# A change to a kernel

A Trainium2 kernel in raw Bass for eight cores. Each change is traced through the code before it is run; then its result is given, and at the end why.

## The inputs

From the reference program:

~~~python
kernel_name = 'mk_adj_preln_d1_adj_r2_b5b278'
_drawn_inputs = setup_inputs
def setup_inputs(seed: int=0):
    np.random.seed(seed)
    _w = jnp.asarray
    def _rec_inputs():
        import jax
        import jax.numpy as jnp
        _gk = jax.random.key(seed)
        x = -0.0001538 + 1 * jax.random.normal(jax.random.fold_in(_gk, 1), (8, 1024, 384), jnp.float32)
        _a = jax.random.bernoulli(jax.random.fold_in(_gk, 2), 0.00195312, (8, 1024, 1024))
        _af = _a.astype(jnp.float32)
        _af = _af * jax.random.uniform(jax.random.fold_in(_gk, 3), (8, 1024, 1024), jnp.float32, 0.05, 0.999992)
        adj = _af
        return (x, adj)
    x, adj = _rec_inputs()
    def _L0_gnn_setup():
        import jax, jax.numpy as jnp
        import numpy as np
        B, N, D, H = (8, 512, 384, 12)
        HD = D // H
        def _split_heads(x):
            b, n, _ = x.shape
            return x.reshape(b, n, H, HD).transpose(0, 2, 1, 3)
        key = jax.random.key(seed)
        ks = jax.random.split(key, 10)
        input_graph = jax.random.normal(ks[0], (B, N, D), dtype=jnp.float32)
        u = jax.random.uniform(ks[1], (B, N, N), dtype=jnp.float32)
        keep = jax.random.uniform(ks[2], (B, N, N)) < 0.15
        adj = jnp.where(keep, u, 0.0)
        s = 1.0 / np.sqrt(D)
        Wq = jax.random.normal(ks[3], (D, D), dtype=jnp.float32) * s
        bq = jnp.zeros((D,), dtype=jnp.float32)
        Wk = jax.random.normal(ks[4], (D, D), dtype=jnp.float32) * s
        bk = jnp.zeros((D,), dtype=jnp.float32)
        Wv = jax.random.normal(ks[5], (D, D), dtype=jnp.float32) * s
        bv = jnp.zeros((D,), dtype=jnp.float32)
        beta = jnp.asarray(0.1, dtype=jnp.float32)
        return {'input_graph': input_graph, 'adj': adj, 'Wq': Wq, 'bq': bq, 'Wk': Wk, 'bk': bk, 'Wv': Wv, 'bv': bv, 'beta': beta}
    _L0_gnn_all = _L0_gnn_setup()
    _L0_gnn_in = {k: v for k, v in _L0_gnn_all.items() if k in ('Wq', 'bq', 'Wk', 'bk', 'Wv', 'bv', 'beta')}
    del _L0_gnn_all
    return {'x': x, 'adj': adj, 'L0_gnn_Wq': _L0_gnn_in['Wq'], 'L0_gnn_bq': _L0_gnn_in['bq'], 'L0_gnn_Wk': _L0_gnn_in['Wk'], 'L0_gnn_bk': _L0_gnn_in['bk'], 'L0_gnn_Wv': _L0_gnn_in['Wv'], 'L0_gnn_bv': _L0_gnn_in['bv'], 'L0_gnn_beta': _L0_gnn_in['beta']}
def setup_inputs(seed=0):
    import zlib
    import numpy as np
    out = dict(_drawn_inputs(seed))
    spreads = {'L0_gnn_bq': (0.0, 0.776), 'L0_gnn_bk': (0.0, 0.8), 'L0_gnn_bv': (0.0, 0.1)}
    factors = {}
    for name, (base, spread) in spreads.items():
        noise = np.random.default_rng([zlib.crc32(name.encode()), seed]).standard_normal(out[name].shape)
        drawn = base * np.exp(spread * noise) if base else spread * noise
        out[name] = jnp.asarray(drawn.astype(out[name].dtype))
    for name, factor in factors.items():
        out[name] = (out[name] * factor).astype(out[name].dtype)
    return out
~~~

## The kernel

This version passes the check below.

~~~python
import math
from contextlib import ExitStack
import concourse.bass as bass
from concourse import mybir
B, N, D, H = 8, 1024, 384, 12
HD = D // H
P = 128
NT = N // P
KC = D // P
GH = P // HD
NG = H // GH
CW = 512
NHALF = N // CW
TPH = CW // P
EPS = 1e-5
SCALE = 1.0 / math.sqrt(HD)
MASKED = 9.0e15
BIG = 3.0e38
TERMS = ((0, 0), (1, 0), (0, 1))
SK = len(TERMS) * HD
PAIR = 2
PAIRS = NT // PAIR
S_SLOTS = 2
P_SLOTS = 4
T_SLOTS = 2 * GH
UNITS = H * NT
PAIR_UNITS = PAIR * H
GROUP_UNITS = PAIR * GH
GROUPS = UNITS // GROUP_UNITS
BLOCKS = 2 * KC * NHALF
K_BLOCKS = KC * NHALF
INVERT_AT, WEIGH_AT, MOVE_AT, TURN_AT, DIVIDE_AT = 3, 2, 10, 11, 13
STEPS = UNITS + DIVIDE_AT
K0, K1, Q0, Q1 = range(4)
BLOCK_ORDER = ((K0, 0), (Q0, 0), (K0, 1), (K1, 0), (Q0, 1), (K1, 1), (K0, 2), (K1, 2), (Q0, 2),
               (Q1, 0), (Q1, 1), (Q1, 2))
FIRST_OF_HALF1 = BLOCK_ORDER.index((K1, 0))
TURN_DURING = BLOCK_ORDER.index((K0, 1))
W_PIECES = ((0, 1), (1, KC))
ADD_FROM = (0, 1, 2, 4, 5, GROUPS - 1)
WEIGH_TOGETHER = 2
LATE_V = 2
EARLY_BLOCKS = BLOCKS - KC
LATE_BLOCKS_FROM = 1
STD_TILES = ((0, 2), (2, TPH), (TPH, NT))
WARM_UP = 12
WARM_AFTER = (0, 4, 0, 1)
X_TILES = ((0, 1), (1, 2), (2, 3), (3, TPH), (TPH, 6), (6, NT))
DMA = 16
STACKED = DMA * len(TERMS)
DVE_HALVES = 3
DVE_MASKS = 2
def piece(c):
    return 0 if c == 0 else 1
def unit(u):
    pair, r = divmod(u, PAIR_UNITS)
    return PAIR * pair + r % PAIR, r // PAIR, r % PAIR
def gnn_layer_kernel(nc, x, adj, Wq, bq, Wk, bk, Wv, bv, beta, out):
    fp32, f32r = mybir.dt.float32, mybir.dt.float32r
    ALU, ACT = mybir.AluOpType, mybir.ActivationFunctionType
    x_t = x.rearrange("(t p) d -> p t d", p=P)
    ctx = ExitStack()
    with ctx:
        def sb(name, shape, where=ctx):
            return where.enter_context(nc.sbuf_tensor(name, shape, fp32))
        def bank(name, banks=1):
            return ctx.enter_context(nc.psum_tensor(name, [P, banks, CW], fp32))
        def sem(name):
            return ctx.enter_context(nc.semaphore(name))
        ident = sb("ident", [P, P])
        b_k, nbq = (sb(n, [P, KC]) for n in ("b_k", "nbq"))
        b_rows = sb("b_rows", [2 * KC, P])
        b_v = sb("b_v", [P, D])
        nbeta = sb("nbeta", [P, 1])
        stats = sb("stats", [P, NT, 6])
        mv = sb("mv", [P, NT, 2])
        veps, rstd, expo = (sb(n, [P, NT]) for n in ("veps", "rstd", "expo"))
        v = sb("v", [P, NT, D])
        adj_t = sb("adj_t", [P, N])
        mask = [sb(f"mask{i}", [P, N]) for i in range(2 * PAIR)]
        adj_early = mask[DVE_MASKS:2 * DVE_MASKS]
        nmax = [sb(f"nmax{i}", [P, PAIR, H]) for i in range(2)]
        rsum = [sb(f"rsum{i}", [P, PAIR, H]) for i in range(2)]
        rinv = [sb(f"rinv{i}", [P, PAIR, GH]) for i in range(2)]
        oT = [sb(f"oT{i}", [P, PAIR, P]) for i in range(2)]
        o_sb = [sb(f"o_sb{i}", [P, PAIR, P]) for i in range(2)]
        x_res = sb("x_res", [P, PAIR, D])
        xb = sb("xb", [P, NT, D])
        ks = sb("ks", [SK, H, N])
        with ExitStack() as early:
            w_raw = [sb(f"w_raw{i}", [P, KC, D], early) for i in range(3)]
        qs = sb("qs", [SK, H, CW])
        with ExitStack() as early:
            wk = sb("wk", [P, 2, KC, D], early)
            k_stage = [sb("k_stage0", [P, 2, N], early)]
            hT0 = sb("hT0", [P, 2, KC, TPH, P], early)
            wv = sb("wv", [P, 2, KC, D], early)
            k_stage += [sb("k_stage1", [P, 2, N], early)]
            sb("unused", [P, CW], early)
            hT1 = sb("hT1", [P, 2, KC, TPH, P], early)
            wq = sb("wq", [P, 2, KC, D], early)
            k_stage += [sb("k_stage2", [P, 2, N], early)]
        q_stage = xb[:].rearrange("p t d -> p (t d)").rearrange("p (c s n) -> p c s n", s=2, c=KC)
        with ExitStack() as units:
            prob = [sb(f"prob{i}", [P, N], units) for i in range(P_SLOTS)]
            pT = [sb(f"pT{i}", [P, NT, PAIR, P], units) for i in range(T_SLOTS)]
        pT = pT[:4] + pT[-1:] + pT[4:-1]
        def stage(s, c, part):
            return k_stage[c][:, part, CW * s:CW * (s + 1)] if s < Q0 else q_stage[:, c, part]
        def h_half(part, i, half):
            return (hT0, hT1)[half][:, part, i]
        def h_tile(part, t):
            return (hT0, hT1)[t // TPH][:, part, :, t % TPH]
        ps_s = bank("ps_s", 2 * S_SLOTS)
        ps_t = [bank(f"ps_t{i}") for i in range(2)]
        ps_o = [bank(f"ps_o{i}") for i in range(2)]
        ps_h = (*ps_t, *ps_o)
        ps_v = ps_o
        def kq_bank(m):
            return ps_s[:, m % 4] if m < EARLY_BLOCKS else ps_o[m % 2][:, 0]
        x_ld = [sem(f"x_ld{i}") for i in range(len(X_TILES))]
        wk_ld, wq_ld = ([sem(f"{n}_ld{i}") for i in range(len(W_PIECES))] for n in ("wk", "wq"))
        wv_ld = sem("wv_ld")
        b_ld, bv_ld, beta_ld = sem("b_ld"), sem("bv_ld"), sem("beta_ld")
        b_mm, b_moved = sem("b_mm"), sem("b_moved")
        c_set = sem("c_set")
        c_neg = sem("c_neg")
        bn_done = sem("bn_done")
        mv_done = sem("mv_done")
        ve_done = sem("ve_done")
        rstd_done = sem("rstd_done")
        xn_done = sem("xn_done")
        ht_mm = sem("ht_mm")
        h_hi, h_lo = sem("h_hi"), sem("h_lo")
        wk_hi, wk_lo = sem("wk_hi"), sem("wk_lo")
        wq_hi, wq_lo = sem("wq_hi"), sem("wq_lo")
        wv_hi, wv_lo = sem("wv_hi"), sem("wv_lo")
        kq_mm = sem("kq_mm")
        kq_hi, kq_lo = sem("kq_hi"), sem("kq_lo")
        st_k = [[sem(f"st_k{c}{j}") for j in range(GH)] for c in range(KC)]
        st_q0 = [[sem(f"st_q0{c}{j}") for j in range(GH)] for c in range(KC)]
        st_q1 = [sem(f"st_q1{j}") for j in range(GH)]
        v_mm, v_ev = sem("v_mm"), sem("v_ev")
        v_copied, v_biased = sem("v_copied"), sem("v_biased")
        kq_full, late_lo = sem("kq_full"), sem("late_lo")
        adj_early_ld, adj_ld = sem("adj_early_ld"), sem("adj_ld")
        m_set = sem("m_set")
        m_part = sem("m_part")
        m_done = sem("m_done")
        qk_done = sem("qk_done")
        max_done = sem("max_done")
        exp_done = sem("exp_done")
        t_done = [sem(f"t_done{i}") for i in range(2)]
        pt_moved = [sem(f"pt_moved{i}") for i in range(2)]
        pv_done = sem("pv_done")
        o_moved = sem("o_moved")
        ot_done = sem("ot_done")
        ri_done = sem("ri_done")
        o_done = sem("o_done")
        res_done = sem("res_done")
        last_res_done = sem("last_res_done")
        xr_ld = sem("xr_ld")
        out_st = sem("out_st")
        def due(step, after):
            n, r = divmod(step - after + 1, GROUP_UNITS)
            return n - 1 if r == 0 and 1 <= n <= GROUPS else None
        def late_term(step):
            i, n = divmod(step - LATE_BLOCKS_FROM, len(TERMS))
            return (EARLY_BLOCKS + i, n) if 0 <= i < BLOCKS - EARLY_BLOCKS else None
        def late_block(step):
            term = late_term(step - 1)
            return term[0] if term is not None and term[1] == len(TERMS) - 1 else None
        def moves_half0(u):
            return "act" if u == UNITS - 1 else "dve"
        def moves_half1(u):
            return "act" if u < UNITS - DVE_HALVES else "dve"
        block = ctx.enter_context(nc.Block())
        def stack_q0(queue, c, j):
            for g, (_, b) in enumerate(TERMS):
                queue.dma_start(qs[HD * g:HD * (g + 1), GH * c + j, :],
                                stage(Q0, c, b)[HD * j:HD * (j + 1)]).then_inc(st_q0[c][j], DMA)
        @block.sync
        def _(sp):
            def load_x(i):
                tiles = slice(*X_TILES[i])
                sp.dma_start(xb[:, tiles, :], x_t[:, tiles, :]).then_inc(x_ld[i], DMA)
            def load_w(i, src, ld, n):
                cols = slice(P * W_PIECES[n][0], P * W_PIECES[n][1])
                sp.dma_start(w_raw[i][:, :, cols], src.rearrange("(c p) n -> p c n", p=P)[:, :, cols]).then_inc(ld, DMA)
            for i in range(4):
                load_x(i)
            load_w(0, Wk, wk_ld[0], 0)
            load_w(1, Wq, wq_ld[0], 0)
            for i, src in enumerate((bk, bq)):
                sp.dma_start(b_rows[KC * i:KC * (i + 1), :], src.rearrange("(c p) -> c p", p=P)).then_inc(b_ld, DMA)
            load_x(4)
            load_x(5)
            load_w(0, Wk, wk_ld[1], 1)
            load_w(1, Wq, wq_ld[1], 1)
            sp.dma_start(w_raw[2][:], Wv.rearrange("(c p) n -> p c n", p=P)).then_inc(wv_ld, DMA)
            sp.dma_start(nbeta[:], beta.rearrange("(o n) -> o n", o=1).to_broadcast([P, 1])).then_inc(beta_ld, DMA)
            for t in range(DVE_MASKS):
                sp.dma_start(adj_early[t][:], adj[P * t:P * (t + 1), :]).then_inc(adj_early_ld, DMA)
            sp.dma_start(b_v[:], bv.rearrange("(o n) -> o n", o=1).to_broadcast([P, D])).then_inc(bv_ld, DMA)
            def stack_k(c, j):
                for g, (a, _) in enumerate(TERMS):
                    sp.dma_start(ks[HD * g:HD * (g + 1), GH * c + j, :],
                                 k_stage[c][HD * j:HD * (j + 1), a]).then_inc(st_k[c][j], DMA)
            for c in range(KC):
                sp.wait_ge(kq_lo, BLOCK_ORDER.index((K1, c)) + 1)
                for j in range(GH):
                    stack_k(c, j)
            sp.wait_ge(kq_lo, BLOCK_ORDER.index((Q0, KC - 1)) + 1)
            for j in range(GH):
                stack_q0(sp, KC - 1, j)
            def stack_q1(j):
                for g, (_, b) in enumerate(TERMS):
                    sp.dma_start(qs[HD * g:HD * (g + 1), j::GH, :],
                                 q_stage[HD * j:HD * (j + 1), :, b]).then_inc(st_q1[j], DMA)
            def rows(a, pair):
                return a[PAIR * P * pair:PAIR * P * (pair + 1), :].rearrange("(s p) d -> p s d", p=P)
            for pair in range(PAIRS):
                if pair >= 1:
                    sp.wait_ge(out_st, DMA * pair)
                sp.dma_start(x_res[:], rows(x, pair)).then_inc(xr_ld, DMA)
                if pair == 1:
                    for j in range(GH):
                        sp.wait_ge(qk_done, PAIR_UNITS * pair + PAIR * (H - GH + j + 1))
                        if j == 0:
                            sp.wait_ge(late_lo, KC)
                        stack_q1(j)
                if pair == PAIRS - 1:
                    sp.wait_ge(res_done, GROUPS - 1)
                    sp.dma_start(rows(out, pair)[:, :, 0:D - P], x_res[:, :, 0:D - P]).then_inc(out_st, DMA)
                    sp.wait_ge(last_res_done, 1)
                    sp.dma_start(rows(out, pair)[:, :, D - P:D], x_res[:, :, D - P:D]).then_inc(out_st, DMA)
                else:
                    sp.wait_ge(res_done, NG * (pair + 1))
                    sp.dma_start(rows(out, pair), x_res[:]).then_inc(out_st, DMA)
            sp.wait_ge(out_st, DMA * (PAIRS + 1))
        @block.gpsimd
        def _(pool):
            nc.gpsimd.memset(ident[:], 0.0).then_inc(c_set, 1)
            nc.gpsimd.memset(expo[:], -0.5).then_inc(c_set, 1)
            pool.wait_ge(c_set, 2)
            nc.gpsimd.affine_select(out=ident[:], in_=ident[:], compare_op=ALU.not_equal, fill=1.0, base=0,
                                    pattern=[[-1, P]], channel_multiplier=1).then_inc(c_set, 1)
            def load_adj(t):
                pool.dma_start(adj_t[:], adj[P * t:P * (t + 1), :]).then_inc(adj_ld, DMA)
            def invert_std(i):
                part = slice(*STD_TILES[i])
                pool.wait_ge(ve_done, i + 1)
                nc.gpsimd.tensor_tensor(rstd[:, part], veps[:, part], expo[:, part], ALU.pow).then_inc(rstd_done, 1)
            invert_std(0)
            invert_std(1)
            for c in range(KC):
                if c == 1:
                    invert_std(2)
                pool.wait_ge(wk_hi, piece(c) + 1)
                cols = slice(P * c, P * (c + 1))
                nc.gpsimd.tensor_tensor(wk[:, 1, :, cols].bitcast(f32r), w_raw[0][:, :, cols], wk[:, 0, :, cols],
                                        ALU.subtract).then_inc(wk_lo, 1)
            load_adj(DVE_MASKS)
            for c in range(KC - 1):
                pool.wait_ge(kq_lo, BLOCK_ORDER.index((Q0, c)) + 1)
                if c == 0:
                    pool.wait_ge(wk_lo, KC)
                    pool.wait_ge(wq_lo, len(W_PIECES))
                else:
                    pool.wait_ge(wv_lo, 1)
                for j in range(GH):
                    stack_q0(pool, c, j)
            def add_x(n):
                pair, g = divmod(n, NG)
                pool.wait_ge(o_done, n + 1)
                pool.wait_ge(xr_ld, DMA * (pair + 1))
                cols = x_res[:, :, P * g:P * (g + 1)]
                nc.gpsimd.tensor_tensor(cols, o_sb[n % 2][:], cols, ALU.add).then_inc(res_done, 1)
            def finish_late():
                pool.wait_ge(bv_ld, DMA)
                for t in range(NT - LATE_V, NT):
                    pool.wait_ge(v_copied, t - (NT - LATE_V) + 1)
                    nc.gpsimd.tensor_tensor(v[:, t, :], v[:, t, :], b_v[:], ALU.add).then_inc(v_biased, 1)
                for m in range(EARLY_BLOCKS, BLOCKS):
                    s, c = BLOCK_ORDER[m]
                    pool.wait_ge(kq_full, m - EARLY_BLOCKS + 1)
                    low = stage(s, c, 1)
                    nc.gpsimd.tensor_tensor(low.bitcast(f32r), low, stage(s, c, 0), ALU.subtract).then_inc(late_lo, 1)
            pool.wait_ge(m_done, DVE_MASKS)
            for t in range(DVE_MASKS, NT):
                m = mask[t % (2 * PAIR)]
                pool.wait_ge(adj_ld, DMA * (t - DVE_MASKS + 1))
                if t >= 2 * PAIR:
                    pool.wait_ge(max_done, PAIR_UNITS * (t // PAIR - 1))
                nc.gpsimd.tensor_scalar(m[:], adj_t[:], 0.0, MASKED, ALU.is_le, ALU.mult).then_inc(m_part, 1)
                nc.gpsimd.tensor_scalar(adj_t[:], adj_t[:], nbeta[:, 0:1], None, ALU.mult).then_inc(m_part, 1)
                pool.wait_ge(m_part, 2 * (t - DVE_MASKS) + 2)
                nc.gpsimd.tensor_tensor(m[:], m[:], adj_t[:], ALU.add).then_inc(m_done, 1)
                if t + 1 < NT:
                    pool.wait_ge(m_done, t + 1)
                    load_adj(t + 1)
                if t == DVE_MASKS:
                    finish_late()
                if t + 1 >= 2 * PAIR:
                    for n in range(ADD_FROM[t + 1 - 2 * PAIR], ADD_FROM[t + 2 - 2 * PAIR]):
                        add_x(n)
        @block.scalar
        def _(act):
            def split_wk(n):
                cols = slice(P * W_PIECES[n][0], P * W_PIECES[n][1])
                act.wait_ge(wk_ld[n], DMA)
                nc.scalar.copy(wk[:, 0, :, cols].bitcast(f32r), w_raw[0][:, :, cols]).then_inc(wk_hi, 1)
            def split_wq(n):
                cols = slice(P * W_PIECES[n][0], P * W_PIECES[n][1])
                act.wait_ge(wq_ld[n], DMA)
                nc.scalar.activation(wq[:, 0, :, cols].bitcast(f32r), w_raw[1][:, :, cols], ACT.Copy,
                                     scale=-SCALE).then_inc(wq_hi, 1)
            def split_h(t):
                act.wait_ge(ht_mm, t + 1)
                nc.scalar.activation(h_tile(0, t).bitcast(f32r),
                                     ps_h[t % 4][:, 0, 0:D].rearrange("p (c n) -> p c n", c=KC),
                                     ACT.Relu).then_inc(h_hi, 1)
            def stage_high(m):
                s, c = BLOCK_ORDER[m]
                act.wait_ge(kq_mm, m + 1)
                if m == 0:
                    act.wait_ge(b_moved, 2)
                if s == Q1:
                    for j in range(GH):
                        act.wait_ge(st_q0[c][j], STACKED)
                nc.scalar.activation(stage(s, c, 0).bitcast(f32r), kq_bank(m), ACT.Identity,
                                     bias=(b_k if s < Q0 else nbq)[:, c:c + 1]).then_inc(kq_hi, 1)
            split_h(0)
            split_h(1)
            split_wk(0)
            split_h(2)
            split_h(3)
            split_wq(0)
            split_wk(1)
            stage_high(0)
            split_wq(1)
            stage_high(1)
            for t in range(TPH, NT):
                split_h(t)
            stage_high(2)
            act.wait_ge(wv_ld, DMA)
            nc.scalar.copy(wv[:, 0].bitcast(f32r), w_raw[2][:]).then_inc(wv_hi, 1)
            for m in range(3, EARLY_BLOCKS):
                stage_high(m)
            def stage_full(m):
                s, c = BLOCK_ORDER[m]
                nc.scalar.activation(stage(s, c, 1), kq_bank(m), ACT.Identity,
                                     bias=nbq[:, c:c + 1]).then_inc(kq_full, 1)
            def copy_v(t):
                act.wait_ge(v_mm, t + 1)
                nc.scalar.copy(v[:, t, :], ps_v[t % 2][:, 0, 0:D]).then_inc(v_copied, 1)
            def exponentials(u):
                t, h, s = unit(u)
                pair = t // PAIR
                act.wait_ge(max_done, u + 1)
                if u % PAIR_UNITS == 0 and pair >= 2:
                    act.wait_ge(ri_done, NG * (pair - 1))
                p = prob[u % P_SLOTS]
                nc.scalar.activation(p[:], p[:], ACT.Exp, bias=nmax[pair % 2][:, s, h:h + 1], scale=-1.0,
                                     accum_out=rsum[pair % 2][:, s, h:h + 1]).then_inc(exp_done, 1)
            def move_pt(u, half):
                act.wait_ge(t_done[half], u + 1)
                if u >= 2 * GROUP_UNITS:
                    act.wait_ge(pv_done, u // GROUP_UNITS - 1)
                if u in (4, 8):
                    for j in range(GH):
                        act.wait_ge(st_k[u // 4][j], STACKED)
                nc.scalar.copy(pT[u // PAIR % T_SLOTS][:, TPH * half:TPH * (half + 1), u % PAIR],
                               ps_t[half][:, 0].rearrange("p (k n) -> p k n", k=TPH)).then_inc(pt_moved[half], 1)
            def move_o(n):
                act.wait_ge(pv_done, n + 1)
                if n >= 2:
                    act.wait_ge(ot_done, n - 1)
                nc.scalar.copy(oT[n % 2][:], ps_o[n % 2][:, 0, 0:PAIR * P].rearrange("p (s n) -> p s n", s=PAIR)).then_inc(o_moved, 1)
            for step in range(STEPS):
                if step < UNITS:
                    exponentials(step)
                n = due(step, MOVE_AT)
                if n is not None:
                    move_o(n)
                if 0 <= step - 2 < UNITS and moves_half1(step - 2) == "act":
                    move_pt(step - 2, 1)
                if 0 <= step - 1 < UNITS and moves_half0(step - 1) == "act":
                    move_pt(step - 1, 0)
                if step < LATE_V:
                    copy_v(NT - LATE_V + step)
                m = late_block(step)
                if m is not None:
                    stage_high(m)
                    stage_full(m)
        @block.vector
        def _(dve):
            def statistics(t):
                for i, (first, _) in enumerate(X_TILES):
                    if t == first:
                        dve.wait_ge(x_ld[i], DMA)
                nc.vector.bn_stats(stats[:, t, :], xb[:, t, :]).then_inc(bn_done, 1)
            def moments(i):
                tiles, part = range(*STD_TILES[i]), slice(*STD_TILES[i])
                for t in tiles:
                    dve.wait_ge(bn_done, t + 1)
                    nc.vector.bn_aggr(mv[:, t, :], stats[:, t, :]).then_inc(mv_done, 1)
                dve.wait_ge(mv_done, part.stop)
                nc.vector.tensor_scalar(veps[:, part], mv[:, part, 1], EPS, None, ALU.add).then_inc(ve_done, 1)
            def normalise(t):
                for i, (first, _) in enumerate(STD_TILES):
                    if t == first:
                        dve.wait_ge(rstd_done, i + 1)
                nc.vector.tensor_scalar(xb[:, t, :], xb[:, t, :], mv[:, t, 0:1], rstd[:, t:t + 1],
                                        ALU.subtract, ALU.mult).then_inc(xn_done, 1)
            def split_h(t):
                dve.wait_ge(h_hi, t + 1)
                nc.vector.scalar_tensor_tensor(h_tile(1, t).bitcast(f32r),
                                               ps_h[t % 4][:, 0, 0:D].rearrange("p (c n) -> p c n", c=KC), 0.0,
                                               h_tile(0, t), ALU.max, ALU.subtract).then_inc(h_lo, 1)
            def stage_low(m):
                s, c = BLOCK_ORDER[m]
                dve.wait_ge(kq_hi, m + 1)
                nc.vector.scalar_tensor_tensor(stage(s, c, 1).bitcast(f32r), kq_bank(m),
                                               (b_k if s < Q0 else nbq)[:, c:c + 1], stage(s, c, 0),
                                               ALU.add, ALU.subtract).then_inc(kq_lo, 1)
            def split_wq(n):
                cols = slice(P * W_PIECES[n][0], P * W_PIECES[n][1])
                dve.wait_ge(wq_hi, n + 1)
                nc.vector.scalar_tensor_tensor(wq[:, 1, :, cols].bitcast(f32r), w_raw[1][:, :, cols], -SCALE,
                                               wq[:, 0, :, cols], ALU.mult, ALU.subtract).then_inc(wq_lo, 1)
            def move_v(t):
                dve.wait_ge(v_mm, t + 1)
                nc.vector.tensor_tensor(v[:, t, :], ps_v[t % 2][:, 0, 0:D], b_v[:], ALU.add).then_inc(v_ev, 1)
            def make_mask(t):
                if t == 0:
                    dve.wait_ge(adj_early_ld, DMA * DVE_MASKS)
                nc.vector.tensor_scalar(mask[t][:], adj_early[t][:], 0.0, MASKED, ALU.is_le, ALU.mult).then_inc(m_set, 1)
                dve.wait_ge(m_set, t + 1)
                nc.vector.scalar_tensor_tensor(mask[t][:], adj_early[t][:], nbeta[:, 0:1], mask[t][:],
                                               ALU.mult, ALU.add).then_inc(m_done, 1)
            for i in range(2):
                for t in range(*STD_TILES[i]):
                    statistics(t)
                moments(i)
                if i == 0:
                    normalise(0)
                    normalise(1)
            split_h(0)
            split_h(1)
            normalise(2)
            normalise(3)
            statistics(4)
            statistics(5)
            split_h(2)
            split_h(3)
            statistics(6)
            statistics(7)
            moments(2)
            split_wq(0)
            dve.wait_ge(b_mm, 1)
            nc.vector.tensor_copy(b_k[:], ps_s[:, 3, 0:KC]).then_inc(b_moved, 1)
            nc.vector.tensor_scalar(nbq[:], ps_s[:, 3, KC:2 * KC], -SCALE, None, ALU.mult).then_inc(b_moved, 1)
            for t in range(TPH, NT):
                normalise(t)
            stage_low(0)
            split_wq(1)
            stage_low(1)
            for t in range(TPH, NT):
                split_h(t)
            stage_low(2)
            dve.wait_ge(wv_hi, 1)
            nc.vector.tensor_tensor(wv[:, 1].bitcast(f32r), w_raw[2][:], wv[:, 0], ALU.subtract).then_inc(wv_lo, 1)
            stage_low(3)
            dve.wait_ge(beta_ld, DMA)
            nc.vector.tensor_scalar(nbeta[:], nbeta[:], -1.0, None, ALU.mult).then_inc(c_neg, 1)
            dve.wait_ge(c_neg, 1)
            for m in range(4, EARLY_BLOCKS):
                stage_low(m)
                if m - 4 < DVE_MASKS:
                    make_mask(m - 4)
            dve.wait_ge(bv_ld, DMA)
            for t in range(NT - LATE_V):
                move_v(t)
            def masked_max(u):
                t, h, s = unit(u)
                dve.wait_ge(qk_done, u + 1)
                if u >= P_SLOTS:
                    dve.wait_ge(t_done[1], u - P_SLOTS + 1)
                if h == 0:
                    dve.wait_ge(m_done, t + 1)
                b = 2 * (u % S_SLOTS)
                nc.vector.tensor_tensor_reduce(
                    out=prob[u % P_SLOTS][:], in0=ps_s[:, b:b + 2, :],
                    in1=mask[t % (2 * PAIR)][:].rearrange("p (a n) -> p a n", a=2), scale=1.0, scalar=BIG,
                    op0=ALU.add, op1=ALU.min, accum_out=nmax[t // PAIR % 2][:, s, h:h + 1]).then_inc(max_done, 1)
            def move_pt(u, half):
                dve.wait_ge(t_done[half], u + 1)
                if u >= 2 * GROUP_UNITS:
                    dve.wait_ge(pv_done, u // GROUP_UNITS - 1)
                if u in (4, 8):
                    for j in range(GH):
                        dve.wait_ge(st_k[u // 4][j], STACKED)
                nc.vector.tensor_copy(pT[u // PAIR % T_SLOTS][:, TPH * half:TPH * (half + 1), u % PAIR],
                                      ps_t[half][:, 0].rearrange("p (k n) -> p k n", k=TPH)).then_inc(pt_moved[half], 1)
            def invert_sums(n):
                pair, g = divmod(n, NG)
                dve.wait_ge(exp_done, GROUP_UNITS * (n + 1))
                if n >= 2:
                    dve.wait_ge(o_done, n - 1)
                nc.vector.reciprocal(rinv[n % 2][:], rsum[pair % 2][:, :, GH * g:GH * (g + 1)]).then_inc(ri_done, 1)
            def divide(n):
                dve.wait_ge(ri_done, n + 1)
                dve.wait_ge(ot_done, n + 1)
                if n >= 2:
                    dve.wait_ge(res_done, n - 1)
                nc.vector.tensor_tensor(o_sb[n % 2][:].rearrange("p s (h d) -> p (s h) d", h=GH),
                                        ps_o[n % 2][:, 0, 0:PAIR * P].rearrange("p (h d) -> p h d", d=HD),
                                        rinv[n % 2][:].rearrange("p s h -> p (s h)").unsqueeze(2).to_broadcast([P, PAIR * GH, HD]),
                                        ALU.mult).then_inc(o_done, 1)
            def add_x(n):
                pair, g = divmod(n, NG)
                dve.wait_ge(o_done, n + 1)
                dve.wait_ge(xr_ld, DMA * (pair + 1))
                cols = x_res[:, :, P * g:P * (g + 1)]
                nc.vector.tensor_tensor(cols, o_sb[n % 2][:], cols, ALU.add).then_inc(last_res_done, 1)
            for step in range(STEPS):
                if step < UNITS:
                    masked_max(step)
                u = step - 2
                if 0 <= u < UNITS and moves_half0(u) == "dve":
                    move_pt(u, 0)
                if 0 <= u < UNITS and moves_half1(u) == "dve":
                    move_pt(u, 1)
                n = due(step, INVERT_AT)
                if n is not None:
                    invert_sums(n)
                n = due(step, DIVIDE_AT)
                if n is not None:
                    divide(n)
                    if n == GROUPS - 1:
                        add_x(n)
        @block.tensor
        def _(pe):
            pe.wait_ge(c_set, 3)
            def warm(times):
                for _ in range(times):
                    nc.tensor.matmul(ps_s[:, 0, 0:P], ident[:], ident[:], start=True, stop=True)
            def turn_h(t):
                pe.wait_ge(xn_done, t + 1)
                if t >= 4:
                    pe.wait_ge(h_lo, t - 3)
                for c in range(KC):
                    last = nc.tensor.transpose(ps_h[t % 4][:, 0, P * c:P * (c + 1)],
                                               xb[:, t, P * c:P * (c + 1)], ident[:])
                last.then_inc(ht_mm, 1)
            def project_kq(m, n):
                s, c = BLOCK_ORDER[m]
                half, w = s % 2, (wk if s < Q0 else wq)
                a, b = TERMS[n]
                if n == 0:
                    if m == EARLY_BLOCKS:
                        pe.wait_ge(v_copied, LATE_V)
                    elif m == BLOCKS - 1:
                        pe.wait_ge(kq_full, 1)
                    elif 4 <= m < EARLY_BLOCKS:
                        pe.wait_ge(kq_lo, m - 3)
                    if m == 3:
                        pe.wait_ge(b_moved, 2)
                if m in (0, FIRST_OF_HALF1):
                    pe.wait_ge(h_lo if b else h_hi, TPH * (half + 1))
                if s == K0:
                    pe.wait_ge(wk_lo if a else wk_hi, c + 1 if a else piece(c) + 1)
                if s == Q0:
                    pe.wait_ge(wq_lo if a else wq_hi, piece(c) + 1)
                for i in range(KC):
                    last = nc.tensor.matmul(kq_bank(m), w[:, a, i, P * c:P * (c + 1)].bitcast(f32r),
                                            h_half(b, i, half).bitcast(f32r),
                                            start=(n == i == 0), stop=(n == len(TERMS) - 1 and i == KC - 1))
                if n == len(TERMS) - 1:
                    last.then_inc(kq_mm, 1)
            def turn_biases():
                pe.wait_ge(b_ld, 2 * DMA)
                nc.tensor.transpose(ps_s[:, 3, 0:2 * KC], b_rows[:], ident[0:2 * KC, 0:2 * KC]).then_inc(b_mm, 1)
            def project_v(t):
                if t == 0:
                    pe.wait_ge(wv_lo, 1)
                if t >= 2:
                    pe.wait_ge(v_ev, t - 1)
                for n, (a, b) in enumerate(TERMS):
                    for i in range(KC):
                        last = nc.tensor.matmul(ps_v[t % 2][:, 0, 0:D], h_tile(a, t)[:, i].bitcast(f32r),
                                                wv[:, b, i].bitcast(f32r),
                                                start=(n == i == 0), stop=(n == len(TERMS) - 1 and i == KC - 1))
                last.then_inc(v_mm, 1)
            def scores(u):
                t, h, s = unit(u)
                if u == 0:
                    for j in range(GH):
                        pe.wait_ge(st_k[0][j], STACKED)
                if t == 0:
                    pe.wait_ge(st_k[h // GH][h % GH], STACKED)
                    pe.wait_ge(st_q0[h // GH][h % GH], STACKED)
                if t == TPH and h < GH:
                    pe.wait_ge(st_q1[h], STACKED)
                if u == 0:
                    pe.wait_ge(kq_lo, EARLY_BLOCKS)
                if u >= S_SLOTS:
                    pe.wait_ge(max_done, u - S_SLOTS + 1)
                for k in range(NHALF):
                    last = nc.tensor.matmul(ps_s[:, 2 * (u % S_SLOTS) + k],
                                            qs[:, h, P * (t % TPH):P * (t % TPH + 1)].bitcast(f32r),
                                            ks[:, h, CW * k:CW * (k + 1)].bitcast(f32r), start=True, stop=True)
                last.then_inc(qk_done, 1)
            def turn_probs(u, half):
                if half == 0:
                    pe.wait_ge(exp_done, u + 1)
                if u >= 1:
                    pe.wait_ge(pt_moved[half], u)
                for k in range(TPH):
                    cols = slice(CW * half + P * k, CW * half + P * (k + 1))
                    last = nc.tensor.transpose(ps_t[half][:, 0, P * k:P * (k + 1)], prob[u % P_SLOTS][:, cols], ident[:])
                last.then_inc(t_done[half], 1)
            def weigh_values(n, k):
                g = n % NG
                if k == 0:
                    pe.wait_ge(pt_moved[0], GROUP_UNITS * (n + 1))
                    if n >= 2:
                        pe.wait_ge(o_done, n - 1)
                    else:
                        pe.wait_ge(kq_full, 2 + n)
                    if n == 0:
                        pe.wait_ge(v_ev, NT - LATE_V)
                        pe.wait_ge(v_biased, LATE_V)
                if k == TPH:
                    pe.wait_ge(pt_moved[1], GROUP_UNITS * (n + 1))
                for j in range(GH):
                    h = GH * g + j
                    last = nc.tensor.matmul(ps_o[n % 2][HD * j:HD * (j + 1), 0, 0:PAIR * P], v[:, k, HD * h:HD * (h + 1)],
                                            pT[(GH * n + j) % T_SLOTS][:, k], start=(k == 0), stop=(k == NT - 1))
                if k == NT - 1:
                    last.then_inc(pv_done, 1)
            def turn_output(n):
                pe.wait_ge(o_moved, n + 1)
                for s in range(PAIR):
                    last = nc.tensor.transpose(ps_o[n % 2][:, 0, P * s:P * (s + 1)], oT[n % 2][:, s], ident[:])
                last.then_inc(ot_done, 1)
            warm(WARM_UP)
            for t in range(TPH):
                turn_h(t)
                warm(WARM_AFTER[t])
            for m in range(EARLY_BLOCKS):
                for n in range(len(TERMS)):
                    project_kq(m, n)
                    if m == 0 and n == len(TERMS) - 1:
                        turn_biases()
                    if m == TURN_DURING and n < 2:
                        for t in (TPH + 2 * n, TPH + 2 * n + 1):
                            turn_h(t)
            for t in range(NT - LATE_V - 1):
                project_v(t)
            scores(0)
            project_v(NT - LATE_V - 1)
            scores(1)
            project_v(NT - LATE_V)
            for step in range(STEPS):
                if step + S_SLOTS < UNITS:
                    scores(step + S_SLOTS)
                if step == 0:
                    project_v(NT - 1)
                u = step - 1
                if 0 <= u < UNITS:
                    turn_probs(u, 0)
                n, k = divmod(step - WEIGH_AT - GROUP_UNITS + 1, NT)
                if 0 <= n < GROUPS and (k + 1) % WEIGH_TOGETHER == 0:
                    for together in range(k + 1 - WEIGH_TOGETHER, k + 1):
                        weigh_values(n, together)
                if 0 <= u < UNITS:
                    turn_probs(u, 1)
                term = late_term(step)
                if term is not None:
                    project_kq(*term)
                n = due(step, TURN_AT)
                if n is not None:
                    turn_output(n)
BATCHED = ("x", "adj")
SHARED = ("L0_gnn_Wq", "L0_gnn_bq", "L0_gnn_Wk", "L0_gnn_bk", "L0_gnn_Wv", "L0_gnn_bv", "L0_gnn_beta")
def kernel(**inputs):
    import numpy as np
    import concourse.bacc as bacc
    from concourse.bass_utils import run_bass_kernel_spmd
    nc = bacc.Bacc("TRN2", target_bir_lowering=False, num_devices=1)
    maps, args = [{} for _ in range(B)], []
    for name in BATCHED + SHARED:
        a = np.ascontiguousarray(inputs[name]).reshape(np.shape(inputs[name]) or (1,))
        for core in range(B):
            maps[core][f"in_{name}"] = a[core] if name in BATCHED else a
        one = maps[0][f"in_{name}"]
        args.append(nc.dram_tensor(f"in_{name}", one.shape, mybir.dt.from_np(one.dtype), kind="ExternalInput").ap())
    args.append(nc.dram_tensor("out", (N, D), mybir.dt.float32, kind="ExternalOutput").ap())
    gnn_layer_kernel(nc, *args)
    r = run_bass_kernel_spmd(nc, maps, core_ids=list(range(B)))
    return np.stack([r.results[core]["out"] for core in range(B)])
~~~

## The check

Each version is built for the chip and then run in the instruction-level simulator with its race detector on. The run must end, and the outputs must be finite and agree with the reference within bounds. A version can fail by a data race, a semaphore race, a deadlock, NaN or inf, wrong values, a read of memory that it has not written, or a refusal by the build. The simulator fills memory that was never written with NaN and refuses most reads of bytes that still belong to an earlier tile.

## Change 1, to the kernel above

~~~diff
--- before.py
+++ after.py
@@ -29,8 +29,10 @@
 GROUPS = UNITS // GROUP_UNITS
 BLOCKS = 2 * KC * NHALF
 K_BLOCKS = KC * NHALF
-INVERT_AT, WEIGH_AT, MOVE_AT, TURN_AT, DIVIDE_AT = 3, 2, 10, 11, 13
+INVERT_AT, WEIGH_AT, MOVE_AT, TURN_AT, DIVIDE_AT = 3, 2, 10, 11, 12
 STEPS = UNITS + DIVIDE_AT
+T_BANKS = 3
+RING_FROM = 10
 K0, K1, Q0, Q1 = range(4)
 BLOCK_ORDER = ((K0, 0), (Q0, 0), (K0, 1), (K1, 0), (Q0, 1), (K1, 1), (K0, 2), (K1, 2), (Q0, 2),
                (Q1, 0), (Q1, 1), (Q1, 2))
@@ -55,6 +57,27 @@
 def unit(u):
     pair, r = divmod(u, PAIR_UNITS)
     return PAIR * pair + r % PAIR, r // PAIR, r % PAIR
+def due(step, after):
+    n, r = divmod(step - after + 1, GROUP_UNITS)
+    return n - 1 if r == 0 and 1 <= n <= GROUPS else None
+def turned_order():
+    order = []
+    for step in range(STEPS):
+        u, n = step - 1, due(step, TURN_AT)
+        if 0 <= u < UNITS:
+            order.append((u, 0))
+        if n is not None:
+            order.append((n, "o"))
+        if 0 <= u < UNITS:
+            order.append((u, 1))
+    first = 2 * RING_FROM
+    banks, last, here = {}, {}, {}
+    for i, turned in enumerate(order):
+        b = i % 2 if i < first else (i - first) % T_BANKS
+        banks[turned], last[turned] = b, here.get(b)
+        here[b] = turned
+    return banks, last
+T_BANK, T_BEFORE = turned_order()
 def gnn_layer_kernel(nc, x, adj, Wq, bq, Wk, bk, Wv, bv, beta, out):
     fp32, f32r = mybir.dt.float32, mybir.dt.float32r
     ALU, ACT = mybir.AluOpType, mybir.ActivationFunctionType
@@ -112,12 +135,12 @@
         def h_tile(part, t):
             return (hT0, hT1)[t // TPH][:, part, :, t % TPH]
         ps_s = bank("ps_s", 2 * S_SLOTS)
-        ps_t = [bank(f"ps_t{i}") for i in range(2)]
-        ps_o = [bank(f"ps_o{i}") for i in range(2)]
-        ps_h = (*ps_t, *ps_o)
-        ps_v = ps_o
+        ps_t = [bank(f"ps_t{i}") for i in range(T_BANKS)]
+        ps_o = bank("ps_o")
+        ps_h = (*ps_t, ps_o)
+        ps_v = (ps_t[2], ps_o)
         def kq_bank(m):
-            return ps_s[:, m % 4] if m < EARLY_BLOCKS else ps_o[m % 2][:, 0]
+            return ps_s[:, m % 4] if m < EARLY_BLOCKS else ps_v[m % 2][:, 0]
         x_ld = [sem(f"x_ld{i}") for i in range(len(X_TILES))]
         wk_ld, wq_ld = ([sem(f"{n}_ld{i}") for i in range(len(W_PIECES))] for n in ("wk", "wq"))
         wv_ld = sem("wv_ld")
@@ -161,9 +184,6 @@
         last_res_done = sem("last_res_done")
         xr_ld = sem("xr_ld")
         out_st = sem("out_st")
-        def due(step, after):
-            n, r = divmod(step - after + 1, GROUP_UNITS)
-            return n - 1 if r == 0 and 1 <= n <= GROUPS else None
         def late_term(step):
             i, n = divmod(step - LATE_BLOCKS_FROM, len(TERMS))
             return (EARLY_BLOCKS + i, n) if 0 <= i < BLOCKS - EARLY_BLOCKS else None
@@ -371,12 +391,12 @@
                     for j in range(GH):
                         act.wait_ge(st_k[u // 4][j], STACKED)
                 nc.scalar.copy(pT[u // PAIR % T_SLOTS][:, TPH * half:TPH * (half + 1), u % PAIR],
-                               ps_t[half][:, 0].rearrange("p (k n) -> p k n", k=TPH)).then_inc(pt_moved[half], 1)
+                               ps_t[T_BANK[u, half]][:, 0].rearrange("p (k n) -> p k n", k=TPH)).then_inc(pt_moved[half], 1)
             def move_o(n):
                 act.wait_ge(pv_done, n + 1)
                 if n >= 2:
                     act.wait_ge(ot_done, n - 1)
-                nc.scalar.copy(oT[n % 2][:], ps_o[n % 2][:, 0, 0:PAIR * P].rearrange("p (s n) -> p s n", s=PAIR)).then_inc(o_moved, 1)
+                nc.scalar.copy(oT[n % 2][:], ps_o[:, 0, 0:PAIR * P].rearrange("p (s n) -> p s n", s=PAIR)).then_inc(o_moved, 1)
             for step in range(STEPS):
                 if step < UNITS:
                     exponentials(step)
@@ -502,7 +522,7 @@
                     for j in range(GH):
                         dve.wait_ge(st_k[u // 4][j], STACKED)
                 nc.vector.tensor_copy(pT[u // PAIR % T_SLOTS][:, TPH * half:TPH * (half + 1), u % PAIR],
-                                      ps_t[half][:, 0].rearrange("p (k n) -> p k n", k=TPH)).then_inc(pt_moved[half], 1)
+                                      ps_t[T_BANK[u, half]][:, 0].rearrange("p (k n) -> p k n", k=TPH)).then_inc(pt_moved[half], 1)
             def invert_sums(n):
                 pair, g = divmod(n, NG)
                 dve.wait_ge(exp_done, GROUP_UNITS * (n + 1))
@@ -515,7 +535,7 @@
                 if n >= 2:
                     dve.wait_ge(res_done, n - 1)
                 nc.vector.tensor_tensor(o_sb[n % 2][:].rearrange("p s (h d) -> p (s h) d", h=GH),
-                                        ps_o[n % 2][:, 0, 0:PAIR * P].rearrange("p (h d) -> p h d", d=HD),
+                                        ps_t[T_BANK[n, "o"]][:, 0, 0:PAIR * P].rearrange("p (h d) -> p h d", d=HD),
                                         rinv[n % 2][:].rearrange("p s h -> p (s h)").unsqueeze(2).to_broadcast([P, PAIR * GH, HD]),
                                         ALU.mult).then_inc(o_done, 1)
             def add_x(n):
@@ -527,6 +547,11 @@
             for step in range(STEPS):
                 if step < UNITS:
                     masked_max(step)
+                n = due(step, DIVIDE_AT)
+                if n is not None:
+                    divide(n)
+                    if n == GROUPS - 1:
+                        add_x(n)
                 u = step - 2
                 if 0 <= u < UNITS and moves_half0(u) == "dve":
                     move_pt(u, 0)
@@ -535,11 +560,6 @@
                 n = due(step, INVERT_AT)
                 if n is not None:
                     invert_sums(n)
-                n = due(step, DIVIDE_AT)
-                if n is not None:
-                    divide(n)
-                    if n == GROUPS - 1:
-                        add_x(n)
         @block.tensor
         def _(pe):
             pe.wait_ge(c_set, 3)
@@ -612,23 +632,31 @@
                                             qs[:, h, P * (t % TPH):P * (t % TPH + 1)].bitcast(f32r),
                                             ks[:, h, CW * k:CW * (k + 1)].bitcast(f32r), start=True, stop=True)
                 last.then_inc(qk_done, 1)
+            def wait_bank(turned):
+                last = T_BEFORE[turned]
+                if last is None:
+                    if T_BANK[turned] == 2:
+                        pe.wait_ge(kq_full, 2)
+                elif last[1] == "o":
+                    pe.wait_ge(o_done, last[0] + 1)
+                else:
+                    pe.wait_ge(pt_moved[last[1]], last[0] + 1)
             def turn_probs(u, half):
                 if half == 0:
                     pe.wait_ge(exp_done, u + 1)
-                if u >= 1:
-                    pe.wait_ge(pt_moved[half], u)
+                wait_bank((u, half))
                 for k in range(TPH):
                     cols = slice(CW * half + P * k, CW * half + P * (k + 1))
-                    last = nc.tensor.transpose(ps_t[half][:, 0, P * k:P * (k + 1)], prob[u % P_SLOTS][:, cols], ident[:])
+                    last = nc.tensor.transpose(ps_t[T_BANK[u, half]][:, 0, P * k:P * (k + 1)], prob[u % P_SLOTS][:, cols], ident[:])
                 last.then_inc(t_done[half], 1)
             def weigh_values(n, k):
                 g = n % NG
                 if k == 0:
                     pe.wait_ge(pt_moved[0], GROUP_UNITS * (n + 1))
-                    if n >= 2:
-                        pe.wait_ge(o_done, n - 1)
+                    if n >= 1:
+                        pe.wait_ge(o_moved, n)
                     else:
-                        pe.wait_ge(kq_full, 2 + n)
+                        pe.wait_ge(kq_full, 3)
                     if n == 0:
                         pe.wait_ge(v_ev, NT - LATE_V)
                         pe.wait_ge(v_biased, LATE_V)
@@ -636,14 +664,15 @@
                     pe.wait_ge(pt_moved[1], GROUP_UNITS * (n + 1))
                 for j in range(GH):
                     h = GH * g + j
-                    last = nc.tensor.matmul(ps_o[n % 2][HD * j:HD * (j + 1), 0, 0:PAIR * P], v[:, k, HD * h:HD * (h + 1)],
+                    last = nc.tensor.matmul(ps_o[HD * j:HD * (j + 1), 0, 0:PAIR * P], v[:, k, HD * h:HD * (h + 1)],
                                             pT[(GH * n + j) % T_SLOTS][:, k], start=(k == 0), stop=(k == NT - 1))
                 if k == NT - 1:
                     last.then_inc(pv_done, 1)
             def turn_output(n):
                 pe.wait_ge(o_moved, n + 1)
+                wait_bank((n, "o"))
                 for s in range(PAIR):
-                    last = nc.tensor.transpose(ps_o[n % 2][:, 0, P * s:P * (s + 1)], oT[n % 2][:, s], ident[:])
+                    last = nc.tensor.transpose(ps_t[T_BANK[n, "o"]][:, 0, P * s:P * (s + 1)], oT[n % 2][:, s], ident[:])
                 last.then_inc(ot_done, 1)
             warm(WARM_UP)
             for t in range(TPH):
@@ -675,14 +704,14 @@
                 if 0 <= n < GROUPS and (k + 1) % WEIGH_TOGETHER == 0:
                     for together in range(k + 1 - WEIGH_TOGETHER, k + 1):
                         weigh_values(n, together)
+                n = due(step, TURN_AT)
+                if n is not None:
+                    turn_output(n)
                 if 0 <= u < UNITS:
                     turn_probs(u, 1)
                 term = late_term(step)
                 if term is not None:
                     project_kq(*term)
-                n = due(step, TURN_AT)
-                if n is not None:
-                    turn_output(n)
 BATCHED = ("x", "adj")
 SHARED = ("L0_gnn_Wq", "L0_gnn_bq", "L0_gnn_Wk", "L0_gnn_bk", "L0_gnn_Wv", "L0_gnn_bv", "L0_gnn_beta")
 def kernel(**inputs):
~~~

### Trace

1. The diff, hunk by hunk.
 - `DIVIDE_AT` goes from 13 to 12, so `STEPS` = 108. `T_BANKS = 3` and `RING_FROM = 10` are new.
 - `due` moves to module level. `turned_order` builds `T_BANK` and `T_BEFORE`.
 - PSUM: three `ps_t` banks and one `ps_o`; `ps_h` and `ps_v` are renamed over them; `kq_bank` uses `ps_v`.
 - `move_pt` on both engines reads `ps_t[T_BANK[u, half]]`. `move_o` reads the single `ps_o`. `divide` reads a ring bank.
 - On the vector queue `divide` moves ahead of `move_pt`.
 - `wait_bank` replaces `pe.wait_ge(pt_moved[half], u)`.
 - `weigh_values` waits on `o_moved` and on `kq_full` 3. `turn_output` writes a ring bank and is issued between the two halves.

2. Space and early phase. The banks number 4 + 3 + 1 = 8, and PSUM has 8. `ps_h[2]` and `ps_v[0]` are both `ps_t[2]`; `ps_h[3]` and `ps_v[1]` are both `ps_o`, so the aliasing of the early phase keeps its old shape. Every `kq_bank` block from 9 on: block 9 in `ps_o`, 10 in `ps_t[2]`, 11 in `ps_o`. Block 9 waits `v_copied` 2, which covers values tiles 6 and 7 in both banks. Block 11 waits `kq_full` 1, the evacuation of block 9.

3. Does the table follow the issue order? PE issues `turn_probs(u, 0)`, weigh, `turn_output(n)`, `turn_probs(u, 1)`, and `turned_order` appends in that order. The first output turn is due at step 18 (u = 17), so entries 0 to 19 are units 0 to 9 with bank = half. (10, 0) takes bank 0 after (9, 0), (10, 1) bank 1 after (9, 1), and (11, 0) bank 2 with no predecessor. For that one, `pe.wait_ge(kq_full, 2)` covers block 10, the last user of `ps_t[2]`. Order and table match.

4. Single `ps_o`. Group 0 starts at step 10 and waits `kq_full` 3, which the scalar queue gives at its step 10 from block 11, finished on PE at step 9. Group n starts at step 10 + 8n and waits `o_moved` n; `move_o(n-1)` sits at scalar step 9 + 8n, after `pv_done` n from PE step 8 + 8n. The overwrite with `start=True` therefore follows the read. `oT` is guarded by `ot_done` n-1. Both hold.

5. Does the moved `divide` close a cycle? `divide(0)` is at vector step 19. It needs `turn_output(0)` at PE step 18, which is ring entry 15 counted from (10, 0), bank 0, predecessor entry 12 = (16, 0). That is `pt_moved[0]` 17, given at vector step 18. (17, 1) follows (16, 1), moved at scalar step 18. (18, 0) follows (17, 0), moved at vector step 19 after `divide(0)`, whose own needs lie at PE step 18. (18, 1) follows the output, `o_done` 1. All point backwards. The last `divide(11)` falls at step 107, and its output turn at step 106 follows (95, 0), `pt_moved[0]` 96. On the pool queue, `add_x(1)` needs `o_done` 2 from step 27, before mask 5 is wanted at unit 49; `divide(6)` at step 67 wants `add_x(4)`, behind `max_done` 48. No deadlock shows.

6. The removed wait. `pe.wait_ge(pt_moved[half], u)` made unit u's half wait until unit u-1's same half had been moved. What else rested on it? `moves_half1` gives units 0 to 92 to the scalar engine and 93 to 95 to the vector engine; `moves_half0` gives 0 to 94 to vector and 95 to scalar. Each `pt_moved` semaphore therefore has two incrementing engines. Formerly (93, 1) was not turned until `pt_moved[1]` reached 93, so the vector increment came after all 93 scalar ones.

7. The last trips with the ring. No output turn falls between units 92 and 95 (u = 89 is the last inside the range), so the predecessor is three entries back:
 - (93, 0) follows (91, 1): `pt_moved[1]` 92.
 - (93, 1) follows (92, 0): `pt_moved[0]` 93.
 - (94, 0) follows (92, 1): `pt_moved[1]` 93.
 - (95, 0) follows (93, 1): `pt_moved[1]` 94.
 - (95, 1) follows (94, 0): `pt_moved[0]` 95.
 
 Can the vector engine's move of (93, 1) increment before the scalar engine's move of (92, 1)? The scalar move sits at its step 94, behind `exponentials(94)`. The vector move sits at its step 95 and waits `t_done[1]` 94 and `pv_done` 10. `t_done[1]` 94 comes from PE step 94, behind `exp_done` 94 (unit 93, scalar step 93), `pt_moved[1]` 92 and `pt_moved[0]` 93. `masked_max(95)` needs `qk_done` 96 and `t_done[1]` 92. Weighing at PE step 94 needs only `pt_moved[1]` 88. None waits for scalar step 94's move. The two increments are unordered, so `wait_ge(pt_moved[1], 93)` before (94, 0) can be met by 92 scalar increments plus the vector one, with bank of (92, 1) still being read.

8. Half 0 at the end, likewise. The vector move of (94, 0) is at vector step 96. The scalar move of (95, 0) waits `t_done[0]` 96, behind `pt_moved[1]` 94 and `exp_done` 96 only. At scalar step 96 no exponential precedes it. So the 95th increment of `pt_moved[0]`, awaited before (95, 1), can be the scalar's, while (94, 0) is still being copied from the bank that (95, 1) overwrites.

9. Is it closed by another count? The totals 96 used by the last weighing are unambiguous, and for units below 92 each semaphore has one engine, whose queue the Trainium skill describes as strict FIFO. The skill also describes engines as independent processors that synchronise only through semaphores, so no order between the scalar and vector moves can be supposed. The gap remains only at the hand-over.

10. Weighing. The bank table, the single `ps_o`, and the step shifts all hold. The hand-over of `pt_moved[1]` at unit 93 and of `pt_moved[0]` at unit 95 lost its ordering wait. The ambiguous increment is the primary fault; an overwritten bank, a data race, would be its consequence on some schedules. The wait at (94, 0) is met first. The forecast is a semaphore race on `pt_moved[1]` near the end of the unit loop.

Verdict before the run: it fails with a semaphore race (chance of passing: 10 in 100).

### Result

The version failed with a semaphore race.

~~~text
SemaphoreRace: DVE (I-1621) increments semaphore 180:pt_moved1 from 93 to 94 and is not ordered after PE (I-3694)'s wait for it >= 93, which can be met by Activation (I-857) (incremented it to 93) and also by this update: on hardware the wait may pass after either.
~~~

## Trying a fix

Step 7 of the trace found this: PE's wait for `pt_moved[1]` >= 93 stands before (94, 0); Activation's update to 93 moves (92, 1), and DVE's update to 94 moves (93, 1). Step 8 names its twin on `pt_moved[0]` at unit 95. Each new mover must wait for its predecessor's count.

~~~diff
--- before.py
+++ after.py
@@ -386,4 +386,6 @@
             def move_pt(u, half):
                 act.wait_ge(t_done[half], u + 1)
+                if half == 0 and u == UNITS - 1:
+                    act.wait_ge(pt_moved[half], u)
                 if u >= 2 * GROUP_UNITS:
                     act.wait_ge(pv_done, u // GROUP_UNITS - 1)
@@ -517,4 +519,6 @@
             def move_pt(u, half):
                 dve.wait_ge(t_done[half], u + 1)
+                if half == 1 and u == UNITS - DVE_HALVES:
+                    dve.wait_ge(pt_moved[half], u)
                 if u >= 2 * GROUP_UNITS:
                     dve.wait_ge(pv_done, u // GROUP_UNITS - 1)
~~~

The vector increment to 94 now follows all 93 scalar ones, and the scalar increment to 96 follows all 95 vector ones, so no awaited count is ambiguous. The new waits could deadlock, but the first needs scalar step 94, fed by `masked_max(94)` and PE step 93, and the second needs vector step 96, fed by PE step 95. All point backwards. A fault in the ring or the single `ps_o`, hidden so far, is the smaller remaining risk. Chance of passing: 90 in 100.

The patched version passed the check.

The run confirms that the two waits bring no deadlock and that the ring and single `ps_o` pass; it was not run on a chip. The patch cures the fault and keeps the whole change. It gives up one overlap at each hand-over: the new mover waits until its predecessor's copy is complete. The hunk in the scalar queue's `move_pt`, for unit 95, was not tested alone, so the run does not prove it necessary.

## Why change 1 failed

The message reports an increment that PE's wait did not count and that is not ordered after the wait. For a wait for at least a count, such an increment is safe when it is ordered after the wait, or after the increments that the wait did count; here neither order exists. Before the change, `pe.wait_ge(pt_moved[half], u)` gave this order, since no half was turned until the same half of the unit before it had been moved.

A chip could be harmed (not run): PE could overwrite the bank of (92, 1) while the scalar engine reads it. The Trainium skill's page "PSUM — Partial Sum Buffer" says that such an overlap on one bank raises `PSUM_COLLISION` and that the reader mostly gets wrong data.

The trace in hindsight. Step 7 decided it, and its ring predecessors, scalar step 94, vector step 95, `pv_done` 10 and the weighing at 88 hold when recounted.

Step 8 has one false phrase, "behind `pt_moved[1]` 94 and `exp_done` 96 only": the scalar move also waits for `pv_done` 95 // 8 - 1 = 10, and PE had already passed `pt_moved[0]` 94 for (94, 1). Neither orders the move of (94, 0), so the second ambiguity, at `pt_moved[0]` 95, stands in the failing version, though no run shows it. The patched version closes it with the wait before the move of (95, 0).

To carry over. When a per-unit wait on a shared counter is replaced by a wait on a ring bank's previous user, check each place where the incrementing engine changes: the dropped wait may have been what ordered one engine's last increment before the other's first.
